# A change to a kernel

A Trainium2 kernel in raw Bass. Each change is traced through the code before it is run; then its result is given, and at the end why.

## The inputs

From the reference program:

~~~python
kernel_name = 'mk_xattn_ffn_d1_seqx_r4_f8a158'
~~~

The reference program's inputs, by name, type and shape:

~~~text
x: float32 [16, 112, 512]
ctx_2048: float32 [16, 375, 512]
mask_BxS2_bk0: bool [16, 375]
L0_ffn_gate_weight: float32 [64, 512]
L0_ffn_gate_up_proj: float32 [64, 384, 512]
L0_ffn_down_proj: float32 [64, 512, 192]
L0_ffn_similarity: float32 [64, 64]
~~~

## The kernel

This version passes the check below. Parts that the changes do not touch are left out, as marked.

~~~python
from contextlib import ExitStack
import concourse.bass as bass
from concourse import mybir
ALU = mybir.AluOpType
ACT = mybir.ActivationFunctionType
AX = mybir.AxisListType.X
F32 = mybir.dt.float32
F32R = mybir.dt.float32r
BF16 = mybir.dt.bfloat16
I32 = mybir.dt.int32
U32 = mybir.dt.uint32
U8 = mybir.dt.uint8
P = 128
B, T, D = 16, 112, 512
# ... lines 15 to 18 left out
E, TOPK, SELK = 64, 8, 4
# ... lines 20 to 22 left out
TOK = B * T
# ... lines 24 to 32 left out
ENTERS = T * TOPK // P
# ... lines 34 to 37 left out
RANKED = [(nt, m) for n, nt, m in SIZES for _ in range(n)]
# ... lines 39 to 41 left out
for _i, (_n, _nt, _m) in enumerate(SIZES):
    _first += _n
    _next = SIZES[_i + 1][1] * SIZES[_i + 1][2] if _i + 1 < len(SIZES) else 0
    CAP_STEPS.append((_first, _nt * _m - _next))
# ... lines 46 to 57 left out
class At:
    def __init__(self, n):
        self.n = n
        self.par, self.turn = n % 2, n // 2
        self.four, self.turn4 = n % 4, n // 4
    def on(self, ring):
        return self.n % ring
    def nth(self, ring):
        return self.n // ring
    def __sub__(self, lag):
        return At(self.n - lag)
# ... lines 69 to 82 left out
        earlier = sum(1 for v in range(self.slot) if v % ring == self.slot % ring and RANKED[v][0] > t)
# ... lines 84 to 97 left out
def program(nc, x, ctx, ctxT, mask, gwT, w1, w2a, w2b, sim, out):
# ... lines 99 to 101 left out
    with ExitStack() as stack:
# ... lines 103 to 111 left out
        def rstd_tiles(name):
            return {k: early.enter_context(nc.sbuf_tensor(f"rstd_{name}_{k}", [T, 1], F32)) for k in ("var", "log", "rough", "square", "half", "exact")}
# ... lines 114 to 119 left out
        bank = [stack.enter_context(nc.psum_tensor(f"bank{i}", [P, 512], F32)) for i in range(8)]
# ... lines 121 to 131 left out
        turn_of = sb("turn_of", [T, P - T, ENTERS])
        column_is = sb("column_is", [T, ENTERS])
# ... lines 134 to 139 left out
        zeros = sb("zeros", [P, D])
# ... lines 141 to 145 left out
        slot8 = [sb(f"slot8_{i}", [P, ENTERS], I32) for i in range(4)]
        token = [sb(f"token_{i}", [P, ENTERS, LINE], I32) for i in range(4)]
# ... lines 148 to 172 left out
        mask_s = sb1("mask_s", [B, M], U8); masked = sb1("masked", [B, M], BF16); of_batch = sb1("of_batch", [B, B, T], BF16)
        st_a = sb1("st_a", [T, 6]); mv_a = sb1("mv_a", [T, 2]); rstd_a = rstd_tiles("a")
# ... lines 175 to 194 left out
        entry8 = sb1("entry8", [T, 2, TOPK]); last8 = sb1("last8", [T, 2, ENTERS])
        early.close()
        w2h.append(sb("w2h1", [P, 2, D], F32R))
        w2l.append(sb("w2l1", [P, D], F32R))
        w1h.append(sb("w1h1", [P, DK, 2 * F], F32R))
        w1l.append(sb("w1l1", [P, DK, 2 * F], F32R))
# ... lines 201 to 212 left out
        c_norm = sem("c_norm"); c_normed = sem("c_normed"); c_renorm = sem("c_renorm"); xn_s = sem("xn_s"); xn2_s = sem("xn2_s"); c_score = sem("c_score"); c_resid = sem("c_resid")
# ... lines 214 to 217 left out
        exps_sb = sem("exps_sb"); rough_a = sem("rough_a"); rough_c = sem("rough_c")
        tabled = [sem(f"tabled{i}") for i in range(4)]
        plan_ps = sem("plan_ps"); c_plan = sem("c_plan")
        w1_in = [sem(f"w1_in{i}") for i in range(RAW1)]; w2_in = sem2("w2_in")
        list_in = [sem(f"list_in{i}") for i in range(LISTS)]
        gathered = [[sem(f"gathered{i}_{t}") for t in range(3)] for i in range(XGS)]; scattered = sem2("scattered"); cleared_sum = sem("cleared_sum"); merged = sem("merged"); kept = sem("kept")
# ... lines 224 to 226 left out
        hh_s = sem("hh_s"); hl_s = sem("hl_s"); ys_s = sem("ys_s")
        linked = sem("linked"); cleared = sem("cleared"); spacer = sem("spacer")
        NORM, NORMED, SCORE, RESID, RENORM, TOP, PLACE, SLOTS = 1, 1, 1, 2, 1, 2, 1, 1
        def split_wait(eng, s, value):
            wait(eng, s, value)
            if not isinstance(value, int):
                eng.sem_inc(spacer, 1)
        def wait(eng, s, value):
            if not isinstance(value, int) or value > 0:
                eng.wait_ge(s, value)
        class Chain:
            count = 0
            def __init__(self, eng, s, told, n):
                self.eng, self.s, self.told, self.base, self.c = eng, s, told, n * told, 0
            def link(self, ins, tell=False, alone=False):
                if tell:
                    self.c += 1
                    ins.then_inc(self.s, 1)
                    yield
                    if self.c < self.told:
                        (split_wait if alone else wait)(self.eng, self.s, self.base + self.c)
                else:
                    Chain.count += 1
                    mine = Chain.count
                    ins.then_inc(linked, 1)
                    yield
                    self.eng.wait_ge(linked, mine)
            def done(self):
                assert self.c == self.told, (self.c, self.told)
            @staticmethod
            def start_again(eng):
                if Chain.count:
                    eng.wait_ge(linked, Chain.count)
                    eng.sem_clear(linked)
                Chain.count = 0
        def taking_turns(slot, *stages):
            going = []
            batches(slot, *((lag, lambda b, stage=stage: going.append(stage(b))) for lag, stage in stages))
# ... lines 265 to 271 stand in the diff
                b = slot - lag
                if 0 <= b.n < B:
                    stage(b)
        LAST = Unit(STATIC)
        def turned(u, t):
            return bank[3 + (u.tile + t) % 2][:, 0:DK * u.m].rearrange("p (c t) -> p c t", c=DK)
        def y_bank(u, t):
            return bank[5 + (u.tile + t) % 3]
        def freed_before(u, t, ring):
            return u.t0 + t if u.loop else max(u.t0 + t - ring + 1, 0)
        def stage(do, n, *args):
            if 0 <= n < STATIC:
                do(Unit(n), *args)
        def early_stage(do, n, *args):
            if 0 <= n <= STATIC:
                do(Unit(n), *args)
        def overs_of(eng):
            eng.wait_ge(c_plan, PLAN)
            return eng.value_load(prow[0:1, NOVERS:NOVERS + 1], min_val=1, max_val=MAX_OVER - 1)
        def over_loop(eng, late, early):
            overs = overs_of(eng)
            with eng.Fori(0, overs) as g:
                late(Unit(STATIC, g))
                early(Unit(STATIC, g + 1))
            return overs
        block = stack.enter_context(nc.Block())
        @block.sync
        def _(sp):
            CLEAR_AT = [B - 1, B, B + 1]
            def load_x(b):
                wait(sp, c_resid, (b.n - XS) * RESID + 1)
                sp.dma_start(xa[b.on(XS)][:], x[b.n]).then_inc(x_in[b.on(XS)], 16)
            def load_ctxT(b):
                wait(sp, score_ps, b.n - CTXS + 1)
                sp.dma_start(ctxT_s[b.on(CTXS)][:], ctxT[b.n]).then_inc(ctxT_in[b.on(CTXS)], 16)
            def load_ctx(b):
                wait(sp, read_ps, b.n - CTXS + 1)
                sp.dma_start(ctx_s[b.on(CTXS)][:], ctx[b.n]).then_inc(ctx_in[b.on(CTXS)], 16)
# ... lines 310 to 322 left out
            def clear_sum(i):
                sp.dma_start(second[i * P:(i + 1) * P, :], zeros[:, 0:D]).then_inc(cleared_sum, 16)
            def slot(s):
# ... lines 326 to 328 left out
                batches(s, (-3, load_x), (-2, load_ctxT), (-1, load_ctx))
# ... lines 330 to 338 left out
                batches(s, (2, store), (3, store_normed))
            sp.dma_start(mask_s[:], mask[:]).then_inc(mask_in, 16)
            phase1(sp, slot)
# ... lines 342 to 376 left out
            for i in range(4):
                sp.wait_ge(tabled[i], B // 4 * ENTERS * 16)
# ... lines 379 to 400 left out
        def _(pool):
# ... lines 402 to 405 left out
            nc.gpsimd.memset(zeros[:], 0.0).then_inc(const_pool, 1)
# ... lines 407 to 420 left out
            nc.gpsimd.affine_select(out=tri[:], in_=tri[:], compare_op=ALU.is_gt, fill=0.0, base=0,
                                    pattern=[[1, T]], channel_multiplier=-1).then_inc(const_pool, 1)
            nc.gpsimd.affine_select(out=tri_incl[:], in_=tri_incl[:], compare_op=ALU.is_ge, fill=0.0, base=0,
                                    pattern=[[1, E]], channel_multiplier=-1).then_inc(const_pool, 1)
            nc.gpsimd.memset(ones_b[:], 1.0).then_inc(const_pool, 1)
            nc.gpsimd.memset(minus[:], -1.0).then_inc(const_pool, 1)
            nc.gpsimd.memset(ones_f[:], 1.0).then_inc(const_pool, 1)
            nc.gpsimd.iota(col_i[:], [[1, MAX_OVER]], base=0, channel_multiplier=0).then_inc(const_pool, 1)
            nc.gpsimd.iota(row_i[:], [[0, 1]], base=0, channel_multiplier=1).then_inc(const_pool, 1)
            nc.gpsimd.affine_select(out=spread_to[:], in_=spread_to[:], compare_op=ALU.is_ge, fill=0.0, base=T * ENTERS,
                                    pattern=[[-ENTERS, P]], channel_multiplier=1).then_inc(cleared, 1)
            nc.gpsimd.affine_select(out=turn_of[:], in_=turn_of[:], compare_op=ALU.not_equal, fill=1.0, base=0,
                                    pattern=[[-ENTERS, P - T], [-1, ENTERS]], channel_multiplier=1).then_inc(const_pool, 1)
            for i in range(4):
                nc.gpsimd.iota(token[i][:, :, 0], [[1, ENTERS]], base=T * (i - 4) - T * ENTERS,
                               channel_multiplier=ENTERS).then_inc(cleared, 1)
            pool.wait_ge(cleared, 15)
            nc.gpsimd.affine_select(out=spread_to[:], in_=spread_to[:], compare_op=ALU.is_ge, fill=0.0,
                                    base=-T * ENTERS + ENTERS - 1, pattern=[[ENTERS, P]], channel_multiplier=-1
                                    ).then_inc(const_pool, 1)
            for i in range(4):
                nc.gpsimd.iota(token[i][0:T, :, 0], [[0, ENTERS]], base=T * (i - 4), channel_multiplier=1).then_inc(const_pool, 1)
            for p in range(2):
                for i in range(NSENT):
                    nc.gpsimd.memset(key[p][:, E + i:E + i + 1], float(i + 1)).then_inc(const_pool, 1)
            for p in range(2):
                nc.gpsimd.memset(pr[p][:, M:MP], 0.0).then_inc(const_pool, 1)
            for i in range(NSENT):
                nc.gpsimd.memset(key8[:, i:i + 1], float(i + 1)).then_inc(const_pool, 1)
            nc.gpsimd.memset(of_expert[:], 0.0).then_inc(const_pool, 1)
            for i in range(XGS):
                nc.gpsimd.memset(xg[i][:], 0.0).then_inc(const_pool, 1)
            nc.gpsimd.memset(run[0][:], 0.0).then_inc(const_pool, 1)
            def enter(b):
                for i in range(GROUPS):
                    if b.n == i * (FILLED // GROUPS) // T:
                        pool.wait_ge(filled[i], ((FILLED // BLANKS // GROUPS) * 2 + (i == 0)) * 16)
                split_wait(pool, c_slots, (b.n + 1) * SLOTS)
# ... lines 459 to 465 stand in the diff
                pool.wait_ge(x1_out[i], stores * 16)
            pool.wait_ge(cleared_sum, TOK // P * 16)
            pool.wait_ge(c_plan, PLAN_STATIC)
            def gather(u):
                split_wait(pool, list_in[u.on(LISTS)], (u.turn(LISTS) + 1) * 16)
                split_wait(pool, xT_ps, u.tiles_freed(XGS))
                for t in range(u.nt):
                    pool.indirect_dma_start(xg[u.on(XGS)][0:u.m, t, :], None, normed,
                                            bass.IndirectOffsetOnAxis(ap=lists[u.on(LISTS)][0:u.m, t, 0:1], axis=0),
                                            bounds_check=TOK - 1, oob_is_err=False).then_inc(gathered[u.on(XGS)][t], 16)
            def scatter(u):
                split_wait(pool, scattered[u.sums()], u.landed_before())
                for t in range(u.nt):
                    split_wait(pool, ys_s, u.t0 + t + 1)
                    pool.indirect_dma_start((out, second)[u.sums()], bass.IndirectOffsetOnAxis(ap=lists[u.on(LISTS)][0:u.m, t, 0:1], axis=0),
                                            ys[u.on(2)][0:u.m, t, :], None, compute_op=ALU.add, bounds_check=TOK - 1, oob_is_err=False
                                            ).then_inc(scattered[u.sums()], 16)
            pool.wait_ge(const_pool, CONSTS)
            gather(Unit(0))
            gather(Unit(1))
            for r in range(STATIC + 2):
                early_stage(gather, r + 2)
                stage(scatter, r - 2)
            def keep_list(u):
                split_wait(pool, scattered[u.sums()], u.landed_before())
                nc.gpsimd.tensor_copy(over_list[:], lists[u.on(LISTS)][:, 0, 0:1]).then_inc(kept, 1)
                nc.gpsimd.tensor_copy(over_wt[:], lists[u.on(LISTS)][:, 0, 1:2].bitcast(F32)).then_inc(kept, 1)
            def scatter_over(u):
                split_wait(pool, kept, (u.n - STATIC + 1) * KEPT)
                split_wait(pool, ys_s, u.t0 + 1)
                pool.indirect_dma_start(second, bass.IndirectOffsetOnAxis(ap=over_list[:], axis=0),
                                        ys[u.on(2)][0:u.m, 0, :], None, compute_op=ALU.add, bounds_check=TOK - 1, oob_is_err=False
                                        ).then_inc(scattered[u.sums()], 16)
            overs = overs_of(pool)
            with pool.Fori(0, overs) as g:
                keep_list(Unit(STATIC, g))
                gather(Unit(STATIC, g + 1))
# ... lines 503 to 507 left out
        def _(dve):
            v = nc.vector
            def norm(b):
                ch = Chain(dve, c_norm, NORM, b.n)
# ... lines 512 to 515 left out
                yield from ch.link(v.tensor_scalar(rstd_a["var"][:], mv_a[:, 1:2], EPS, None, ALU.add), tell=True)
                ch.done()
            def newton(ch, r):
                yield from ch.link(v.tensor_tensor(r["square"][:], r["rough"][:], r["rough"][:], ALU.mult))
                yield from ch.link(v.tensor_scalar(r["half"][:], r["square"][:], r["var"][:], -0.5, ALU.mult, ALU.mult))
                yield from ch.link(v.scalar_tensor_tensor(r["exact"][:], r["half"][:], 1.5, r["rough"][:], ALU.add, ALU.mult))
            def normed_x(b):
                ch = Chain(dve, c_normed, NORMED, b.n)
                dve.wait_ge(rough_a, (b.n + 1) * 2)
                yield from newton(ch, rstd_a)
                yield from ch.link(v.tensor_scalar(shift_a[:], mv_a[:, 0:1], -1.0, rstd_a["exact"][:], ALU.mult, ALU.mult), tell=True)
                ch.done()
            def norm_and_scale(b):
# ... lines 529 to 537 left out
            def resid(b):
                ch = Chain(dve, c_resid, RESID, b.n)
                dve.wait_ge(probs_sb, b.n + 1)
                yield from ch.link(v.reciprocal(rinv[:], rsum[b.par][:]))
                yield from ch.link(v.tensor_scalar(rval[:], nmax[b.par][:], NEG / 2, rinv[:], ALU.is_lt, ALU.mult))
                dve.wait_ge(read_ps, b.n + 1)
                wait(dve, x1_out[b.on(STORED)], b.nth(STORED) * 16)
                wait(dve, xn2_s, b.n - STORED + 1)
                yield from ch.link(v.scalar_tensor_tensor(x1[b.on(STORED)][:], bank[3][0:T, :], rval[:], xa[b.on(XS)][:], ALU.mult, ALU.add), tell=True, alone=True)
                yield from ch.link(v.bn_stats(st_c[:], x1[b.on(STORED)][:]))
                yield from ch.link(v.bn_aggr(mv_c[:], st_c[:]))
                yield from ch.link(v.tensor_scalar(rstd_c["var"][:], mv_c[:, 1:2], EPS, None, ALU.add), tell=True)
                ch.done()
            def renormed_x(b):
# ... lines 552 to 557 left out
            def top(b):
# ... lines 559 to 573 left out
            def place_entries(b):
                ch = Chain(dve, c_place, PLACE, b.n)
                dve.wait_ge(exps_sb, b.n + 1)
                dve.wait_ge(place_ps, b.n + 1)
                wait(dve, spread_ps, b.n)
                yield from ch.link(v.tensor_tensor(placed[:], bank[6][0:T, 0:E], mk[b.par][:, 1, :], ALU.mult))
                yield from ch.link(v.max(entry8[:, 0, :], placed[:]))
                wide = [T, TOPK, E]
                yield from ch.link(v.tensor_tensor(of_entry[:], placed[:].unsqueeze(1).to_broadcast(wide),
                                                   entry8[:, 0, :].unsqueeze(2).to_broadcast(wide), ALU.is_equal))
                yield from ch.link(v.tensor_tensor(of_entry[:], of_entry[:], eall[b.par][:].unsqueeze(1).to_broadcast(wide), ALU.mult))
                yield from ch.link(v.tensor_reduce(w8[:], of_entry[:], AX, ALU.add))
                yield from ch.link(v.tensor_reduce(s8[:], w8[:], AX, ALU.add))
                yield from ch.link(v.scalar_tensor_tensor(s8c[:], esum[b.par][:], 1e-12, s8[:], ALU.mult, ALU.max))
                yield from ch.link(v.reciprocal(s8i[:], s8c[:]))
                yield from ch.link(v.tensor_scalar(entry8[:, 1, :], w8[:], s8i[:], None, ALU.mult))
                yield from ch.link(v.tensor_scalar(last8[:, 0, :], column_is[:], entry8[:, 0, TOPK - 1:TOPK], None, ALU.mult))
                yield from ch.link(v.tensor_scalar(last8[:, 1, :], column_is[:], entry8[:, 1, TOPK - 1:TOPK], None, ALU.mult), tell=True)
                ch.done()
            def publish(b):
                ch = Chain(dve, c_slots, SLOTS, b.n)
                dve.wait_ge(spread_ps, b.n + 1)
                wait(dve, tabled[b.four], b.turn4 * ENTERS * 16)
                yield from ch.link(v.tensor_scalar(slot8[b.four][:], bank[7][:, 0:ENTERS], -1.0, float(PAD_LIST), ALU.mult, ALU.add))
                yield from ch.link(v.tensor_copy(token[b.four][:, :, 1].bitcast(F32), bank[7][:, ENTERS:2 * ENTERS]))
                yield from ch.link(v.tensor_scalar(token[b.four][:, :, 0], token[b.four][:, :, 0], 4 * T, None, ALU.add), tell=True)
                ch.done()
# ... lines 601 to 624 left out
            def turns(*chains):
                going = list(chains)
                while going:
                    going = [c for c in going if next(c, "ended") != "ended"]
            def remap():
                yield from ch.link(v.tensor_scalar(prim[:], bank[0][0:E, 0:E], 0.0, None, ALU.is_gt))
                yield from ch.link(v.tensor_scalar(pen[:], prim[:], -1.0, NEG, ALU.add, ALU.mult))
                yield from ch.link(v.tensor_tensor(candm[:], sime[:], prim[:], ALU.mult))
                yield from ch.link(v.tensor_tensor(cand[:], candm[:], pen[:], ALU.add))
                yield from ch.link(v.max(best[:], cand[:]))
                yield from ch.link(v.max_index(bidx[:], best[:], cand[:]))
                yield from ch.link(v.tensor_copy(bidxf[:], bidx[:, 0:1]))
                yield from ch.link(v.scalar_tensor_tensor(repl[:], best[:, 0:1], THRESH, rep[:], ALU.is_ge, ALU.mult))
                yield from ch.link(v.tensor_tensor(diff[:], bidxf[:], row[0:E], ALU.subtract))
                yield from ch.link(v.scalar_tensor_tensor(of_expert[:, 2:3], diff[:], repl[:], row[0:E], ALU.mult, ALU.add), tell=True)
            def ranks():
                yield from ch.link(v.tensor_copy(tot[:], bank[0][0:E, 80:81]))
                yield from ch.link(v.scalar_tensor_tensor(all_keys[:], bank[0][0:E, 128:192], float(E), col[0:E, 0:E], ALU.mult, ALU.subtract))
                yield from ch.link(v.tensor_scalar(own_key[:], tot[:], float(E), row[0:E], ALU.mult, ALU.subtract))
                yield from ch.link(v.tensor_scalar(ahead[:], all_keys[:], own_key[:], None, ALU.is_gt))
                yield from ch.link(v.tensor_reduce(rank[:], ahead[:], AX, ALU.add))
                yield from ch.link(v.tensor_scalar(perm[:], col[0:E, 0:E], rank[:], None, ALU.is_equal))
            def replaceable():
                yield from ch.link(v.tensor_copy(cp[:], bank[0][0:E, 64:65]))
                yield from ch.link(v.tensor_copy(of_expert[:, 1:2], bank[0][0:E, 80:81]))
                yield from ch.link(v.tensor_tensor(sec[:], of_expert[:, 1:2], cp[:], ALU.is_gt))
                yield from ch.link(v.tensor_scalar(rep[:], cp[:], 0.0, sec[:], ALU.is_le, ALU.mult))
            def static_rows():
                yield from ch.link(v.tensor_copy(prow[:, 0:2 * E], bank[0][0:1, 256:256 + 2 * E]), tell=True)
            def overs():
                yield from ch.link(v.tensor_copy(of_rank[:], bank[0][0:E, 192:196]))
                yield from ch.link(v.tensor_scalar(over_is[:], over_thr[:], of_rank[:, 1:2], None, ALU.is_lt))
                yield from ch.link(v.tensor_reduce(nover[:], over_is[:], AX, ALU.add))
                yield from ch.link(v.tensor_scalar(nover_b[:], ones_b[0:E, 0:16], nover[:], None, ALU.mult), tell=True)
            def over_rows():
                yield from ch.link(v.tensor_copy(cum[:], bank[0][0:E, 208:209]))
                yield from ch.link(v.tensor_tensor(before_[:], cum[:], nover[:], ALU.subtract))
                yield from ch.link(v.scalar_tensor_tensor(entry[:], of_rank[:, 0:1], float(LIST), cap[:], ALU.mult, ALU.add))
                yield from ch.link(v.tensor_scalar(begun[:], col[0:E, :], before_[:], None, ALU.is_ge))
                yield from ch.link(v.scalar_tensor_tensor(owns[:], col[0:E, :], cum[:], begun[:], ALU.is_lt, ALU.mult))
                yield from ch.link(v.scalar_tensor_tensor(first[:], before_[:], -float(OVER), entry[:], ALU.mult, ALU.add))
                yield from ch.link(v.tensor_scalar(of_rank[:, 3:4], first[:], -float(PAD_LIST), None, ALU.add), tell=True)
            def over_row_values():
                yield from ch.link(v.tensor_scalar(prow[:, NOVERS:NOVERS + 1], bank[0][0:1, 224:225], 1.0, None, ALU.max))
                yield from ch.link(v.tensor_tensor(over_at[:], plan_row[0:1, 384:512], over_row[:], ALU.mult))
                yield from ch.link(v.scalar_tensor_tensor(prow[:, 2 * E:2 * E + MAX_OVER], plan_row[0:1, 0:MAX_OVER], float(PAD_LIST),
                                                          over_at[:], ALU.add, ALU.add))
                yield from ch.link(v.tensor_copy(prow[:, 2 * E + MAX_OVER:2 * E + 2 * MAX_OVER],
# ... lines 673 to 688 stand in the diff
            dve.wait_ge(plan_ps, 2)
            turns(static_rows())
            turns(overs())
            dve.wait_ge(plan_ps, 3)
            turns(over_rows())
            dve.wait_ge(plan_ps, 4)
            turns(over_row_values())
            ch.done()
            def h_gate(u):
                W = u.rows
                dve.wait_ge(silu_s, u.n * 2 + 1)
                dve.wait_ge(gu_ps, u.n * 3 + 2)
                wait(dve, hh_s, u.n)
                wait(dve, hl_s, u.n)
                v.tensor_tensor(h[:, 0, 0:W], sg[:, 0, 0:W], bank[1][:, 0:W], ALU.mult).then_inc(h_s, 1)
            def h_rest(u):
                W = u.rows
                dve.wait_ge(silu_s, u.n * 2 + 2)
                dve.wait_ge(gu_ps, u.n * 3 + 3)
                v.tensor_tensor(h[0:FR, 1, 0:W], sg[0:FR, 1, 0:W], bank[2][FR:P, 0:W], ALU.mult).then_inc(h_s, 1)
                v.tensor_tensor(h[FR:P, 1, 0:W], sg[0:FR, 1, 0:W], bank[2][FR:P, 0:W], ALU.mult).then_inc(h_s, 1)
            def h_low(u):
                W = u.rows
                dve.wait_ge(h_s, u.n * 3 + 3)
                dve.wait_ge(hh_s, u.n + 1)
                wait(dve, y_ps, u.tiles_freed(2))
                v.tensor_tensor(hl[u.on(2)][:, :, 0:W], h[:, :, 0:W], hh[u.on(2)][:, :, 0:W].bitcast(F32),
                                ALU.subtract).then_inc(hl_s, 1)
            def x_low(u, ts):
                wait(dve, gu_ps, u.units_freed(2) * 3)
                for t in ts:
                    if t < u.nt:
                        dve.wait_ge(xh_s, u.t0 + t + 1)
                        part = slice(t * u.m, (t + 1) * u.m)
                        v.tensor_tensor(xl[u.on(2)][:, :, part], turned(u, t),
                                        xh[u.on(2)][:, :, part].bitcast(F32), ALU.subtract).then_inc(xl_s, 1)
            def w1_low(u):
                dve.wait_ge(w1h_s, u.n + 1)
                wait(dve, gu_ps, u.units_freed(2) * 3)
                v.tensor_tensor(w1l[u.on(2)][:].rearrange("p c f -> p (c f)"), raw1[u.on(RAW1)][:],
                                w1h[u.on(2)][:].rearrange("p c f -> p (c f)").bitcast(F32), ALU.subtract).then_inc(w1l_s, 1)
# ... lines 730 to 756 left out
        def _(act):
            a = nc.scalar
            def copy_pT(b):
                act.wait_ge(pT_ps, b.n + 1)
                wait(act, read_ps, b.n - 1)
                a.copy(pT[b.par][:], bank[2][0:MC, 0:MK * T].rearrange("p (c t) -> p c t", c=MK)).then_inc(pT_sb, 1)
            def copy_xn2T(b):
                act.wait_ge(xn2T_ps, b.n + 1)
                wait(act, logit_ps, b.n - 1)
                a.copy(xn2T[b.par][:], bank[4][:, 0:DK * T].rearrange("p (c t) -> p c t", c=DK)).then_inc(xn2T_sb, 1)
            def exps(b):
                act.wait_ge(c_top, b.n * TOP + 1)
                wait(act, c_place, (b.n - 1) * PLACE)
                a.activation(eall[b.par][:], key[b.par][:, 0:E], ACT.Exp, accum_out=esum[b.par][:]).then_inc(exps_sb, 1)
            def norm_x(b):
                act.wait_ge(c_normed, (b.n + 1) * NORMED)
                wait(act, xnT_ps, b.n - 1)
                a.activation(xn[b.par][:], xa[b.on(XS)][:], ACT.Identity, bias=shift_a[:], scale=rstd_a["exact"][:]).then_inc(xn_s, 1)
            def norm_x1(b):
                act.wait_ge(c_renorm, (b.n + 1) * RENORM)
                wait(act, xn2T_ps, b.n - STORED + 1)
                wait(act, xn2_out[b.on(STORED)], b.nth(STORED) * 16)
                a.activation(xn2[b.on(STORED)][:], x1[b.on(STORED)][:], ACT.Identity, bias=shift_c[:], scale=rstd_c["exact"][:]).then_inc(xn2_s, 1)
            def exp_scores(b):
                act.wait_ge(c_score, (b.n + 1) * SCORE)
                wait(act, c_resid, (b.n - 1) * RESID)
                wait(act, pT_ps, b.n - 1)
                a.activation(pr[b.par][:, 0:M], bank[1][0:T, 0:M], ACT.Exp, bias=nmax[b.par][:],
                             accum_out=rsum[b.par][:]).then_inc(probs_sb, 1)
            def copy_xnT(b):
                act.wait_ge(xnT_ps, b.n + 1)
                wait(act, score_ps, b.n - 1)
                a.activation(xnT[b.par][:], bank[0][:, 0:DK * T].rearrange("p (c t) -> p c t", c=DK), ACT.Copy, scale=SCALE).then_inc(xnT_sb, 1)
            def rough(s, c, links, r):
                def stage(b):
                    act.wait_ge(c, (b.n + 1) * links)
                    a.activation(r["log"][:], r["var"][:], ACT.Ln).then_inc(s, 1)
                    act.wait_ge(s, b.n * 2 + 1)
                    a.activation(r["rough"][:], r["log"][:], ACT.Exp, scale=-0.5).then_inc(s, 1)
                return stage
# ... lines 797 to 804 stand in the diff
                W = u.rows
                act.wait_ge(gu_ps, u.n * 3 + 1)
                wait(act, h_s, u.n * 3)
                a.activation(sg[:, 0, 0:W], bank[0][:, 0:W], ACT.Silu).then_inc(silu_s, 1)
            def silu_rest(u):
                W = u.rows
                act.wait_ge(gu_ps, u.n * 3 + 3)
                a.activation(sg[0:FR, 1, 0:W], bank[2][0:FR, 0:W], ACT.Silu).then_inc(silu_s, 1)
            def h_high(u):
                W = u.rows
                act.wait_ge(h_s, u.n * 3 + 3)
                wait(act, y_ps, u.tiles_freed(2))
                a.copy(hh[u.on(2)][:, :, 0:W], h[:, :, 0:W]).then_inc(hh_s, 1)
            def y_out(u):
                if u.loop:
                    split_wait(act, kept, (u.n - STATIC + 1) * KEPT)
                wait(act, scattered[u.sums()], u.landed_before() if u.loop else u.landed(2))
                for t in range(u.nt):
                    act.wait_ge(y_ps, u.t0 + t + 1)
                    of_row = over_wt[:] if u.loop else lists[u.on(LISTS)][0:u.m, t, 1:2].bitcast(F32)
                    a.activation(ys[u.on(2)][0:u.m, t, :], y_bank(u, t)[0:u.m, :], ACT.Copy, scale=of_row).then_inc(ys_s, 1)
            def x_high(u, ts):
                wait(act, gu_ps, u.units_freed(2) * 3)
                for t in ts:
                    if t < u.nt:
                        act.wait_ge(xT_ps, u.t0 + t + 1)
                        a.copy(xh[u.on(2)][:, :, t * u.m:(t + 1) * u.m], turned(u, t)).then_inc(xh_s, 1)
            def w1_high(u):
                act.wait_ge(w1_in[u.on(RAW1)], (u.turn(RAW1) + 1) * 16 * W1_PARTS)
                wait(act, gu_ps, u.units_freed(2) * 3)
                a.copy(w1h[u.on(2)][:].rearrange("p c f -> p (c f)"), raw1[u.on(RAW1)][:]).then_inc(w1h_s, 1)
            def w2_high(u):
                act.wait_ge(w2_in[u.on(2)], (u.turn(2) + 1) * 32)
                wait(act, y_ps, u.tiles_freed(2))
                b = u.on(2)
                a.copy(w2h[b][:, 0, :], raw2[b][:, 0, :])
                a.copy(w2h[b][0:FR, 1, :], raw2[b][0:FR, 1, :]).then_inc(w2h_s, 1)
            w1_high(Unit(0))
# ... lines 843 to 864 left out
        def _(pe):
            pe.wait_ge(const_pool, 1)
            def turn_probs(b):
# ... lines 868 to 872 left out
            def turn_xn2(b):
# ... lines 874 to 878 left out
            def scores(b):
# ... lines 880 to 890 left out
            def readout(b):
# ... lines 892 to 895 left out
                    mm = pe.matmul(bank[3][0:T, :], pT[b.par][:, c, :], ctx_s[b.on(CTXS)][:, c, :],
                                   start=(c == 0), stop=(c == MK - 1))
                mm.then_inc(read_ps, 1)
            def logits(b):
                pe.wait_ge(xn2T_sb, b.n + 1)
                wait(pe, c_top, b.n * TOP)
                for c in range(DK):
                    mm = pe.matmul(bank[5][0:T, 0:E], xn2T[b.par][:, c, :], gw_s[:, c, :],
                                   start=(c == 0), stop=(c == DK - 1))
                mm.then_inc(logit_ps, 1)
            def places(b):
                pe.wait_ge(c_top, (b.n + 1) * TOP)
                wait(pe, c_place, b.n * PLACE)
                pe.matmul(bank[6][0:T, 0:E], ones_b[0:2, 0:T], list_base[:], start=True, stop=False)
                pe.matmul(bank[6][0:T, 0:E], tri[:], mk[b.par][:, 1, :], start=False, stop=False)
                mm = pe.matmul(bank[6][0:T, 0:E], minus[:], run[b.par][:, 1, :], start=False, stop=True)
                mm.then_inc(place_ps, 1)
            def spread(b):
                pe.wait_ge(c_place, (b.n + 1) * PLACE)
                wait(pe, c_slots, b.n * SLOTS)
                both = bank[7][:, 0:2 * ENTERS].rearrange("p (v k) -> p v k", v=2)
                pe.matmul(both, ident[0:T, :], entry8[:, :, 0:ENTERS], start=True, stop=False)
                pe.matmul(both, spread_to[:], last8[:], start=False, stop=True).then_inc(spread_ps, 1)
            def turn_xn(b):
                pe.wait_ge(xn_s, b.n + 1)
                wait(pe, xnT_sb, b.n)
                for c in range(DK):
                    mm = pe.transpose(bank[0][:, c * T:(c + 1) * T], xn[b.par][:, c * P:(c + 1) * P], ident[0:T, 0:T])
                mm.then_inc(xnT_ps, 1)
            def totals():
                pe.wait_ge(c_top, B * TOP)
                pe.matmul(bank[0][0:E, 0:E], ones_b[0:T, 0:E], run[0][:, 0, :], start=True, stop=True)
                pe.matmul(bank[0][0:E, 64:80], run[0][:, 0, :], ones_b[0:T, 0:16], start=True, stop=True)
                pe.matmul(bank[0][0:E, 80:96], run[0][:, 1, :], ones_b[0:T, 0:16], start=True, stop=True)
                pe.matmul(bank[0][0:E, 128:192], ones_b[0:T, 0:E], run[0][:, 1, :], start=True, stop=True).then_inc(plan_ps, 1)
            def slot(s):
                if s.n == 1:
                    pe.wait_ge(const_pool, CONSTS)
# ... lines 934 to 943 stand in the diff
            pe.matmul(bank[0][0:1, 256 + E:256 + 2 * E], of_expert[:, 2:3], perm[:], start=True, stop=True)
            pe.matmul(bank[0][0:E, 192:196], perm[:], of_expert[:], start=True, stop=True).then_inc(plan_ps, 1)
            pe.wait_ge(c_plan, 3)
            pe.matmul(bank[0][0:E, 208:224], tri_incl[:], nover_b[:], start=True, stop=True)
            pe.matmul(bank[0][0:1, 224:240], nover_b[:, 0:1], ones_b[0:E, 0:16], start=True, stop=True).then_inc(plan_ps, 1)
            pe.wait_ge(c_plan, 4)
            pe.matmul(bank[1][0:1, 0:128], of_rank[:, 3:4], owns[:], start=True, stop=True)
            pe.matmul(bank[1][0:1, 128:256], of_rank[:, 2:3], owns[:], start=True, stop=True)
            pe.matmul(bank[1][0:1, 384:512], ones_f[:], owns[:], start=True, stop=True).then_inc(plan_ps, 1)
            pe.wait_ge(c_plan, PLAN)
            def turn_rows(u, ts):
                for t in ts:
                    if t < u.nt:
                        pe.wait_ge(gathered[u.on(XGS)][t], (u.turn_of_tile(XGS, t) + 1) * 16)
                        wait(pe, xl_s, freed_before(u, t, 2))
                        for c in range(DK):
                            mm = pe.transpose(turned(u, t)[:, c, :], xg[u.on(XGS)][0:u.m, t, c * P:(c + 1) * P],
                                              ident[0:u.m, 0:u.m])
                        mm.then_inc(xT_ps, 1)
            def gate_up(u, m):
                W = u.rows
                b = u.on(2)
                pe.wait_ge(w1l_s, u.n + 1)
                pe.wait_ge(xl_s, u.t0 + u.nt)
                if m == 0:
                    wait(pe, silu_s, u.n * 2)
                else:
                    wait(pe, h_s, u.n * 3)
                for c in range(DK):
                    wh, wl = w1h[b][:, c, m * P:(m + 1) * P], w1l[b][:, c, m * P:(m + 1) * P]
                    mh, ml = xh[b][:, c, 0:W], xl[b][:, c, 0:W]
                    pe.matmul(bank[m][:, 0:W], wh, mh, start=(c == 0), stop=False)
                    pe.matmul(bank[m][:, 0:W], wh, ml, start=False, stop=False)
                    mm = pe.matmul(bank[m][:, 0:W], wl, mh, start=False, stop=(c == DK - 1))
                mm.then_inc(gu_ps, 1)
            def down(u):
                b = u.on(2)
                pe.wait_ge(hl_s, u.n + 1)
                pe.wait_ge(w2l_s, u.n + 1)
                for t in range(u.nt):
                    wait(pe, ys_s, freed_before(u, t, 3))
                    s = slice(t * u.m, (t + 1) * u.m)
                    o = y_bank(u, t)[0:u.m, :]
                    pe.matmul(o, hh[b][:, 0, s], w2h[b][:, 0, :], start=True, stop=False)
                    pe.matmul(o, hh[b][:, 0, s], w2l[b][:], start=False, stop=False)
# ... lines 989 to 994 stand in the diff
                stage(gate_up, r, 0)
                early_stage(turn_rows, r + 1, (2,))
                stage(gate_up, r, 1)
                stage(gate_up, r, 2)
                stage(down, r - 1)
            down(Unit(STATIC - 1))
            def late(u):
                for m in range(3):
                    gate_up(u, m)
                down(u)
            over_loop(pe, late, lambda u: turn_rows(u, (0,)))
DVE_CONSTS = 13 + len(CAP_STEPS)
CONSTS = 19 + PADS // BLANKS + XGS + 3 * NSENT
# ... lines 1008 to 1014 stand in the diff
    from concourse.bass_utils import run_bass_kernel_spmd
    ctx = np.pad(np.asarray(ctx_2048), ((0, 0), (0, MP - M), (0, 0)))
    ctxT = ctx.transpose(0, 2, 1).reshape(B, DK, P, MP).transpose(0, 2, 1, 3)
    ctx = ctx.reshape(B, MK, MC, D).transpose(0, 2, 1, 3)
    gwT = np.asarray(L0_ffn_gate_weight).T.reshape(DK, P, E).transpose(1, 0, 2)
    gu = np.asarray(L0_ffn_gate_up_proj)
    gate, up = gu[:, :F], gu[:, F:]
    w1 = np.concatenate([gate[:, :P], up[:, :P], gate[:, P:], up[:, P:]], axis=1)
    w1 = w1.transpose(0, 2, 1).reshape(E, DK, P, 2 * F).transpose(0, 2, 1, 3).reshape(E, P, DK * 2 * F)
    w2 = np.asarray(L0_ffn_down_proj).transpose(0, 2, 1)
    data = {
        "in_x": np.asarray(x), "in_ctx": ctx, "in_ctxT": ctxT,
        "in_mask": np.asarray(mask_BxS2_bk0), "in_gwT": gwT, "in_w1": w1,
        "in_w2a": w2[:, :P], "in_w2b": w2[:, P:], "in_sim": np.asarray(L0_ffn_similarity),
    }
    data = {k: np.ascontiguousarray(a) for k, a in data.items()}
    nc = bacc.Bacc("TRN2", target_bir_lowering=False, num_devices=1)
    args = [nc.dram_tensor(k, a.shape, mybir.dt.from_np(a.dtype), kind="ExternalInput").ap() for k, a in data.items()]
    args.append(nc.dram_tensor("out_rows", (TOK, D), F32, kind="ExternalOutput").ap())
    program(nc, *args)
    rows = run_bass_kernel_spmd(nc, [data], core_ids=[0]).results[0]["out_rows"]
    return rows[:TOK].reshape(B, T, D)
~~~

## The check

Each version is built for the chip and then run in the instruction-level simulator with its race detector on. The run must end, and the outputs must be finite and agree with the reference within bounds. A version can fail by a data race, a semaphore race, a deadlock, NaN or inf, wrong values, a read of memory that it has not written, or a refusal by the build. The simulator fills memory that was never written with NaN and refuses most reads of bytes that still belong to an earlier tile.

## Change 1, to the kernel above

~~~diff
--- before.py
+++ after.py
@@ -265,7 +265,7 @@
             while going:
                 going = [chain for chain in going if next(chain, "ended") != "ended"]
         def phase1(eng, body):
-            for n in range(-3, B + 5):
+            for n in range(-3, B + 4):
                 body(At(n))
         def batches(slot, *stages):
             for lag, stage in stages:
@@ -459,7 +459,7 @@
                 for k in range(ENTERS):
                     pool.indirect_dma_start(table, bass.IndirectOffsetOnAxis(ap=slot8[b.four][:, k:k + 1], axis=0),
                                             token[b.four][:, k, :], None).then_inc(tabled[b.four], 16)
-            phase1(pool, lambda s: batches(s, (4, enter)))
+            phase1(pool, lambda s: batches(s, (3, enter)))
             for i in range(STORED):
                 stores = len(range(i, B, STORED))
                 pool.wait_ge(xn2_out[i], stores * 16)
@@ -673,16 +673,22 @@
                                                  plan_row[0:1, MAX_OVER:2 * MAX_OVER]), tell=True)
             def slot(s):
                 Chain.start_again(dve)
-                if s.n == TOTALS_AT + 1:
-                    dve.wait_ge(plan_ps, 1)
-                    turns(place_entries(s - 4), replaceable(), ranks(), remap())
-                else:
-                    taking_turns(s, (4, place_entries), (3, top), (-1, norm_and_scale), (2, renormed_x))
+                taking_turns(s, (2, renormed_x), (3, top), (-1, norm_and_scale))
+                taking_turns(s, (4, publish))
                 taking_turns(s, (0, score))
                 if s.n == 0:
                     constants()
-                taking_turns(s, (1, resid))
-                taking_turns(s, (4, publish))
+                if s.n == TOTALS_AT:
+                    dve.wait_ge(plan_ps, 1)
+                    turns(place_entries(s - 3), replaceable(), ranks(), remap())
+                    return
+                going = []
+                batches(s, (3, lambda b: going.append(place_entries(b))))
+                for chain in going:
+                    for _ in range(AHEAD):
+                        next(chain)
+                batches(s, (1, lambda b: going.append(resid(b))))
+                turns(*going)
             dve.wait_ge(const_pool, 1)
             v.tensor_copy(of_batch[:], ident[0:B, 0:B].unsqueeze(2).to_broadcast([B, B, T])).then_inc(of_batch_s, 1)
             phase1(dve, slot)
@@ -797,8 +803,8 @@
             nc.scalar.preload_act_table_set("natural_log_exp_and_others")
             act.wait_ge(mask_in, 16)
             a.activation(masked[:], mask_s[:], ACT.Copy, scale=NEG, bias=-NEG).then_inc(masked_s, 1)
-            phase1(act, lambda s: batches(s, (1, copy_pT), (-1, rough(rough_a, c_norm, NORM, rstd_a)), (2, norm_x1),
-                                          (3, exps), (-1, norm_x), (2, copy_xn2T), (0, exp_scores), (-1, copy_xnT),
+            phase1(act, lambda s: batches(s, (1, copy_pT), (2, norm_x1), (-1, rough(rough_a, c_norm, NORM, rstd_a)), (3, exps),
+                                          (2, copy_xn2T), (-1, norm_x), (0, exp_scores), (-1, copy_xnT),
                                           (1, rough(rough_c, c_resid, RESID, rstd_c))))
             nc.scalar.preload_act_table(ACT.Silu)
             def silu_gate(u):
@@ -934,10 +940,10 @@
                 if s.n == 2:
                     pe.wait_ge(const_in, 32)
                     pe.wait_ge(const_dve, DVE_CONSTS)
-                batches(s, (1, turn_probs), (0, scores), (1, readout), (2, turn_xn2), (-1, turn_xn), (2, logits), (3, places))
+                batches(s, (1, turn_probs), (0, scores), (4, spread), (2, turn_xn2), (3, places))
                 if s.n == TOTALS_AT:
                     totals()
-                batches(s, (4, spread))
+                batches(s, (1, readout), (2, logits), (-1, turn_xn))
             phase1(pe, slot)
             pe.wait_ge(c_plan, 1)
             pe.matmul(bank[0][0:1, 256:256 + E], of_expert[:, 0:1], perm[:], start=True, stop=True)
@@ -989,6 +995,9 @@
                     pe.matmul(o, hl[b][:, 0, s], w2h[b][:, 0, :], start=False, stop=False)
                     pe.matmul(o, hh[b][:, 1, s], w2h[b][:, 1, :], start=False, stop=False)
                     pe.matmul(o, hl[b][:, 1, s], w2h[b][:, 1, :], start=False, stop=True).then_inc(y_ps, 1)
+            pe.wait_ge(tabled[(B - 1) % 4], B // 4 * ENTERS * 16)
+            for i in range(WARM):
+                pe.matmul(bank[0][:, 0:256], zeros[:, 0:P], zeros[:, 0:256], start=True, stop=True)
             turn_rows(Unit(0), (0, 1, 2))
             for r in range(STATIC):
                 early_stage(turn_rows, r + 1, (0, 1))
@@ -1008,7 +1017,9 @@
 NOVERS = 2 * E + 2 * MAX_OVER
 KEPT = 2
 PLAN_STATIC, PLAN = 2, 5
+WARM = 8
 TOTALS_AT = B + 2
+AHEAD = 5
 def kernel(x, ctx_2048, mask_BxS2_bk0, L0_ffn_gate_weight, L0_ffn_gate_up_proj, L0_ffn_down_proj, L0_ffn_similarity):
     import numpy as np
     import concourse.bacc as bacc
~~~

### Trace

**1. The diff, hunk by hunk.**
- `phase1`: the last slot falls from B+4 = 20 to B+3 = 19, on every engine.
- Pool: `enter` goes from lag 4 to lag 3.
- DVE `slot`: `renormed_x`, `top`, `norm_and_scale` first; `publish` before `score`; `place_entries` at lag 3, five links ahead, then interleaved with `resid`. The totals branch moves to slot 18 and returns early.
- ACT: `norm_x1` goes before the `rough_a` stage, and `norm_x` behind `copy_xn2T`.
- PE: `spread` moves up; `readout`, `logits` and `turn_xn` go last.
- PE after the plan: a wait on `tabled[3]`, then eight matmuls of `zeros` into `bank[0]`.
- Constants `WARM` and `AHEAD`.

**2. Does the shorter range drop a batch?** The largest printed lag is 4. For b = 15 that is slot 19, and `range(-3, 20)` includes 19. `store_normed` has lag 3 (slot 18), and `CLEAR_AT` ends at 17. Slot 20 held no batch. SP lines 330 to 338 are left out, so any other use of slot 20 there is not visible.

**3. Pool.** `enter(b)` is still visited for b = 0 to 15 in order and waits `c_slots >= (b.n + 1) * SLOTS`. The lag sets only the loop index at which it is emitted. Pool has no other stage in this phase, so the instruction stream is the same.

**4. Middle trip, slot s = 8, DVE against ACT.** DVE interleaves `renormed_x(6)`, `top(5)`, `norm_and_scale(9)`. ACT now runs `copy_pT(7)`, `norm_x1(6)`, then `rough_a(9)`. Can DVE stop at `rough_a >= 20` before it has issued what `norm_x1(6)` needs, `c_renorm >= 7`?

`norm` has at least the links that fill `st_a`, `mv_a` and `var`, so the `rough_a` wait comes in round 4 at the earliest. `renormed_x` is first in each round; if its left-out body matches `normed_x` (three Newton links and a told one), its told link goes out in round 4 just before that wait. Its body, lines 552 to 557, is one line longer than `normed_x`. An extra wait there leaves the count at four; an extra link would not. This margin rests on lines not shown.

The other inputs are older: `rough_c(6)` ended ACT's slot 7, and `logits(5)` was in PE's slot 7.

**5. PE in slot 8.** `turn_probs(7)` needs `exp_scores(7)`, from ACT slot 7. `scores(8)` needs `copy_xnT(8)`, from ACT slot 7, fed by `turn_xn(8)` at the end of PE slot 7.

`spread(4)` waits `c_place >= 5` and `c_slots >= 4`; `place_entries(4)` and `publish(3)` were both in DVE slot 7. `turn_xn2(6)` takes `norm_x1(6)`. `places(5)` waits `c_top >= 12`, told by the opening group of DVE slot 8, and `c_place >= 5`, told in slot 7. `logits(6)` waits the same `c_top` and `copy_xn2T(6)`. `turn_xn(9)` needs `norm_x(9)`, whose ACT predecessors need only `top(5)` and `turn_xn2(6)`. No edge points to a later item.

**6. The rest of DVE slot 8.** `publish(4)` waits `spread_ps >= 5`, and on PE only `turn_probs` and `scores` precede that spread in the slot. `score(8)` follows `scores(8)`. `place_entries(5)` waits `exps_sb >= 6`, `place_ps >= 6` and `spread_ps >= 5`; all producers are free to run. `resid(7)` waits `read_ps >= 8`; `readout(7)` needs `copy_pT(7)`, first in ACT's slot. ACT's `exp_scores(8)` wants `c_resid >= 14`, met by `resid(6)` in slot 7. This slot closes without a cycle.

**7. Is `mk` read before it lands?** `top(5)` and `place_entries(5)` are now in one slot, and DVE does not wait after `top`'s last told link. The Trainium skill, on the Vector engine, says program order does not make a same-engine read-after-write safe. The read is instead behind `dve.wait_ge(place_ps, b.n + 1)`, and `places` itself waits `pe.wait_ge(c_top, (b.n + 1) * TOP)`. That chain puts the completed `top` before the read.

**8. Five links ahead.** `link` emits, yields, and waits on resumption. Five calls emit `placed`, the maximum, two `of_entry` writes and `w8`; `turns` resumes with the wait for `w8`. There are eleven links, so `next(chain)` does not run out. `resid` shares none of the scratch names. The count in `linked` covers both chains; DVE is strict FIFO, and `start_again` waits for the full count before the clear.

**9. Single buffers.** `entry8` and `last8` are rewritten after `spread_ps >= b.n`. `bank[6]` is rewritten by `places(b)` after `c_place >= b`; `bank[7]` after `c_slots >= b`. `mv_c`, read by `renormed_x(6)`, is rewritten by `resid(7)` later in the slot. `shift_c` is rewritten after `rough_c(6)`, which ACT issues after `norm_x1(5)`. `shift_a` is rewritten after `rough_a(9)`, which follows `norm_x(8)` on ACT's FIFO. `eall[b.par]` is protected by `c_place >= b - 1`.

**10. Edge trips.** At slots -3 to -1 only lag -1 stages have a batch on DVE. `constants()` still runs at slot 0, and the first lag-3 use is slot 3, after PE's `DVE_CONSTS` wait.

At slot 18 DVE issues `top(15)`, then `publish(14)`, whose `spread(14)` needs `place_entries(14)` of slot 17. PE issues `places(15)` and then `totals`, which needs only `c_top >= 32`. DVE then passes `plan_ps >= 1` and runs `place_entries(15)` with the plan chains. `rep` is the fourth link of `replaceable`, used in `remap`'s eighth round; `perm` is waited for by round 7, before `remap` tells. The `return` skips only `resid(17)`, which does not exist. At slot 19 `spread(15)` and `publish(15)` finish.

**11. `bank[0]` at totals.** The last `turn_xn` is for b = 15 at slot 14, and `scores(15)` waited for its copy to `xnT`. The totals therefore overwrite nothing still being read.

**12. Warm-up matmuls.** `zeros` is `[P, D]` F32, a persistent `sb` tile, set by Pool under `const_pool`; PE waited for `CONSTS` at slot 1. The operands are 128 columns against 256, inside one bank. DVE's last reads of `bank[0]` precede `c_plan = PLAN`, which PE already waited for. Later `gate_up` writes begin with `start=(c == 0)` on the same engine.

The wait is 16 // 4 * 7 * 16 = 448, with ENTERS = 896 / 128 = 7. Batches 3, 7, 11, 15 give 28 DMAs of 16, exactly 448. Pool's `enter(15)` needs `publish(15)`, already issued, and nothing later from PE.

**13. Weighing.** No fault was found. The riskiest new access is `mk` in the same slot as `top`, closed by `place_ps` through PE's `c_top` wait. The remaining doubt is a deadlock from the left-out link count in `renormed_x`, or an unseen SP use of slot 20. The forecast is that the version passes.

Verdict before the run: it passes the check (chance of passing: 83 in 100).

### Result

The version passed the check. It also gave the right result on a Trainium2 chip.

## Why change 1 passed

A near version failed with a data race:

~~~text
PsumBankConflict: PSUM bank conflict (core 0): DVE READ(bank7) and the earlier PE WRITE(bank7) both use PSUM bank 7, partitions 0-31, and nothing orders them: the earlier instruction is PE instruction #453 and engine DVE is only synchronized with PE instructions through #452.
Prior Instruction I-12351 :  PE Matmult wait:S[c_slots]>=15 out=[dt.float32@bank7_set:[[512, 128], [1, 14]]] in=[dt.float32@entry8_set:[[16, 112], [8, 2], [1, 7]], dt.float32@ident_set:[[128, 112], [1, 128]]] start_tensor_calc=True stop_tensor_calc=False tile_size=(128, 128) tile_position=(0, 0) 
[cut]
~~~

From that version to this one:

~~~diff
--- before.py
+++ after.py
@@ -693,5 +693,4 @@
             v.tensor_copy(of_batch[:], ident[0:B, 0:B].unsqueeze(2).to_broadcast([B, B, T])).then_inc(of_batch_s, 1)
             phase1(dve, slot)
-            turns(publish(At(B - 1)))
             dve.wait_ge(plan_ps, 2)
             turns(static_rows())
@@ -947,5 +946,4 @@
                 batches(s, (1, readout), (2, logits), (-1, turn_xn))
             phase1(pe, slot)
-            spread(At(B - 1))
             pe.wait_ge(c_plan, 1)
             pe.matmul(bank[0][0:1, 256:256 + E], of_expert[:, 0:1], perm[:], start=True, stop=True)
~~~

`bank[7]` is a single buffer, kept right by one `spread` and one `publish` per batch. `spread(b)` waits `c_slots >= b.n * SLOTS` before rewriting the bank, and `publish(b)` waits `dve.wait_ge(spread_ps, b.n + 1)` before reading it. For b = 15 the values are 15 and 16, and both stages run once, in slot 19, the last of `range(-3, B + 4)`.

The near version also ran both for `At(B - 1)` after `phase1`. The repeated `spread` again waits for `c_place` 16, already told, and `c_slots` 15, told by batch 14, so it does not wait for the first `publish(15)`. The repeated `publish` again waits `spread_ps` 16, already told by the first `spread(15)`.

The message shows that matmul: `wait:S[c_slots]>=15`, output of 14 columns (2 * 7) in `bank7`, PE instruction #453, with DVE synchronized only through #452. Likely #452 is the first `spread(15)`'s told matmul and #453 opens the repeated one; which `publish` read is cut off. The rule is the Trainium skill's PSUM page: two engines on one bank and quadrant must be ordered by semaphore. Without the two calls, `spread(15)` runs once, after `publish(14)`, and `publish(15)` runs once, after `spread(15)`.

The trace in hindsight. The forecast was right. Steps 2, 9 and 10 decide it: slot 19 is included, `bank[7]` is rewritten after `c_slots >= b`, and `spread(15)` and `publish(15)` finish there once.

Step 5 is false in "need only `top(5)` and `turn_xn2(6)`": `norm_x1(6)` waits `c_renorm` 7, `copy_pT(7)` waits `pT_ps` 8, `rough_a(9)` waits `c_norm` 10. Step 10 is false in "skips only `resid(17)`": the `return` also skips the lag-3 `place_entries(15)`, run in the `turns` call before it.

Steps 4 and 2 left doubts on the unprinted `renormed_x` and SP lines; the pass removes both for this version. Step 11 relied on the unprinted body of `scores`.

To carry over. When a pipeline's slot range is shortened and its stages are moved, check that each last-batch stage is issued exactly once, in the loop or after it. A repeated stage finds its absolute semaphore waits already met, so they do not order it behind readers or writers issued after the increments that they count.
